# A change to a kernel

A Trainium2 kernel in raw Bass for eight cores. Each change is traced through the code before it is run; then its result is given, and at the end why.

## The inputs

The reference program's inputs, by name, type and shape, before any split over the cores:

~~~text
L0_attn_x: float32 [8, 2048, 1024]
L0_attn_time_decay: float32 [1024]
L0_attn_time_first: float32 [1024]
L0_attn_time_mix_k: float32 [1, 1, 1024]
L0_attn_time_mix_v: float32 [1, 1, 1024]
L0_attn_time_mix_r: float32 [1, 1, 1024]
L0_attn_W_k: float32 [1024, 1024]
L0_attn_W_v: float32 [1024, 1024]
L0_attn_W_r: float32 [1024, 1024]
L0_attn_W_o: float32 [1024, 1024]
L0_ffn_wqkv: float32 [2, 1024, 1536]
L0_ffn_q_scale: float32 [2, 64]
L0_ffn_k_scale: float32 [2, 64]
L0_ffn_wo: float32 [2, 512, 1024]
L0_ffn_ln_g: float32 [2, 1024]
L0_ffn_ln_b: float32 [2, 1024]
L0_ffn_w1: float32 [2, 1024, 5460]
L0_ffn_b1: float32 [2, 5460]
L0_ffn_w2: float32 [2, 2730, 1024]
L0_ffn_b2: float32 [2, 1024]
~~~

## The kernel

This version passes the check below. Parts that the changes do not touch are left out, as marked.

~~~python
import math
import numpy as np
from contextlib import ExitStack
import concourse.bass as bass
import concourse.mybir as mybir
from concourse.bass_utils import run_bass_kernel_spmd
F32 = mybir.dt.float32
BF16 = mybir.dt.bfloat16
AF = mybir.ActivationFunctionType
ALU = mybir.AluOpType
AX = mybir.AxisListType
T = 2048
D = 1024
# ... lines 14 to 22 left out
FT = 512
NF = T // FT
NT = T // 128
NPS = 4 * NF
# ... lines 27 to 74 left out
        self.sem = sem
# ... lines 76 to 78 left out
    def tick(self, *name):
        self.n += 1
        if name:
            self.table[name] = self.n
        return 1
    def at(self, *name):
        return self.table.get(name, 1) if self.dry else self.table[name]
# ... lines 86 to 92 left out
def build(nc):
# ... lines 94 to 116 left out
    with es:
        sem = lambda nm: es.enter_context(nc.semaphore(nm))
        pe_done, dve_done, act_done, pool_done = (
            Done(sem("pe_done")), Done(sem("dve_done")),
            Done(sem("act_done")), Done(sem("pool_done")))
# ... lines 122 to 152 left out
        def smw(nm):
            o, w = SMALL_OFF[nm]
            return SMW[:, o:o + w]
# ... lines 156 to 189 left out
        NU = fsb("NU", [128, CH], F32)
# ... lines 191 to 255 left out
        class Ffn:
            def __init__(self, l):
# ... lines 258 to 265 left out
                self.HB = bsb("HB", [128, CH, FT], BF16)
# ... lines 267 to 279 left out
                self.TP = [ps(f"tp{i}", 1024, BF16) for i in range(2)]
                pb.close()
        A, F = [], []
        for l in range(2):
            A.append(Attn(l))
            F.append(Ffn(l))
# ... lines 286 to 333 left out
        def out_pe(pe, g):
# ... lines 335 to 338 left out
            elif g == 13:
# ... lines 340 to 404 left out
        def qkv_pe(pe, l, n, w):
            R = A[l]
            if w == 0:
                pe.wait_ge(dve_done.sem, dve_done.at("hq", l, n, 1))
                if n == 1 and l:
                    pe.wait_ge(act_done.sem, act_done.at("gelu", 0, NF - 1, NJ - 1))
                    pe.wait_ge(dve_done.sem, dve_done.at("ys", 0, NF - 1, 3, 1))
# ... lines 412 to 414 left out
                elif n > 2:
# ... lines 416 to 426 left out
        def score_pe(pe, l, n, hp):
# ... lines 428 to 441 left out
            elif hp == 1:
# ... lines 443 to 445 left out
            elif hp == 2:
# ... lines 447 to 476 left out
        def ptr_pe(pe, l, n, hp, h):
# ... lines 478 to 483 left out
            elif u:
# ... lines 485 to 491 left out
            i.then_inc(pe_done.sem, pe_done.tick("tp", l, n, hp, h))
# ... lines 493 to 545 left out
        def attn_pe(pe, l):
            R = A[l]
            for n in range(3):
                if l == 0:
                    if n == 0:
                        pe.wait_ge(dve_done.sem, dve_done.at("dd", NPS - 1))
                    elif n == 1:
# ... lines 553 to 560 left out
                    qkv_pe(pe, l, n, w)
            pe.wait_ge(pool_done.sem, pool_done.at("qn", l, 0))
            qk_tr(pe, R.ptr()[:, 0:512], R.QKB[:, 0, 0:512])
            qk_tr(pe, R.ptr()[:, 512:1024], R.QKB[:, 0, 512:1024]
                  ).then_inc(pe_done.sem, pe_done.tick("qkt", l, 0))
            score_pe(pe, l, 0, 0)
            for n in range(NT):
                ahead = n + 2 < NT
                if ahead:
                    qkv_pe(pe, l, n + 2, 0)
                score_pe(pe, l, n, 1)
                ptr_pe(pe, l, n, 0, 0)
                if n:
                    pv_pe(pe, l, n - 1, 3)
                ptr_pe(pe, l, n, 0, 1)
                if ahead:
                    qkv_pe(pe, l, n + 2, 1)
                    qkv_pe(pe, l, n + 2, 2)
                if n:
                    ot_pe(pe, l, n - 1)
                pv_pe(pe, l, n, 0)
                ptr_pe(pe, l, n, 1, 0)
                if n:
                    wo_pe(pe, l, n - 1, 0)
                if n + 1 < NT:
                    qkt_pe(pe, l, n + 1)
                score_pe(pe, l, n, 2)
                ptr_pe(pe, l, n, 1, 1)
                if n:
                    wo_pe(pe, l, n - 1, 1)
                score_pe(pe, l, n, 3)
                ptr_pe(pe, l, n, 2, 0)
                pv_pe(pe, l, n, 1)
                ptr_pe(pe, l, n, 2, 1)
                if n + 1 < NT:
                    score_pe(pe, l, n + 1, 0)
                ptr_pe(pe, l, n, 3, 0)
                pv_pe(pe, l, n, 2)
                if n + 1 == NT:
                    zt_pe(pe, l, 0, 0)
                ptr_pe(pe, l, n, 3, 1)
            pv_pe(pe, l, NT - 1, 3)
            zt_pe(pe, l, 0, 1)
            ot_pe(pe, l, NT - 1)
            wo_pe(pe, l, NT - 1, 0)
            wo_pe(pe, l, NT - 1, 1)
        def tp(l, fb, p, half):
            if fb:
                return F[l].TP[half][:]
            return A[l].bank((0, 1, 2, 5)[2 * p + half]).bitcast(BF16)
        def zt_pe(pe, l, fb, p):
            R = F[l]
            pe.wait_ge(dve_done.sem, dve_done.at("zn", l, fb, 2 * p + 1))
            for half in range(2):
                if fb == 0:
# ... lines 616 to 623 stand in the diff
                        i = pe.transpose(
                            tp(l, fb, p, half)[:, cc * 256 + tt * 128:
                                               cc * 256 + tt * 128 + 128],
                            R.ZN[:, 2 * p + tt, c * 128:c * 128 + 128], cbf("ident"))
                i.then_inc(pe_done.sem, pe_done.tick("zt", l, fb, p, half))
# ... lines 629 to 635 stand in the diff
                        pe.wait_ge(dve_done.sem, dve_done.at("ya", l, NT - 1, 1))
                    if fb == 0 and j % 4 == 0:
                        pe.wait_ge(w1_in[l][j // 4], 16)
                    if fb or j >= 2:
                        pe.wait_ge(dve_done.sem,
                                   dve_done.at("hact", l, fb, j - 2) if j >= 2
                                   else dve_done.at("hact", l, fb - 1, NJ - 2 + j))
                    for bank, s_ in ((R.BG[jp], 2 * j + 1), (R.BA[jp], 2 * j)):
                        for kc in range(CH):
                            i = pe.matmul(bank[:],
                                          R.W1G[j // 4][:, kc, s_ % 8 * 128:
                                                        s_ % 8 * 128 + 128],
                                          R.HB[:, kc, :], start=(kc == 0),
                                          stop=(kc == CH - 1))
                        i.then_inc(pe_done.sem,
                                   pe_done.tick("w1g" if s_ % 2 else "w1a", l, fb, j))
                if fb == 0:
                    pe.wait_ge(w2_in[l], 96)
                for tc in range(4):
                    if l == 0 and fb == NF - 1 and tc == 3:
                        pe.wait_ge(act_done.sem, act_done.at("gelu", 0, fb, NJ - 2))
                        for n in range(3):
                            hq_pe(pe, 1, n)
                        pe.wait_ge(wa_in[1], 16)
                        for w in range(3):
                            qkv_pe(pe, 1, 0, w)
                    for half in range(2):
                        first = tc == 0 and half == 0
                        if first:
                            pe.wait_ge(dve_done.sem, dve_done.at("hact", l, fb, NJ - 3))
                            if fb:
                                pe.wait_ge(dve_done.sem, dve_done.at("ys", l, fb - 1, 3, 0))
                        elif fb or tc:
                            pe.wait_ge(dve_done.sem,
                                       dve_done.at("ys", l, fb, tc - 1, half) if tc
                                       else dve_done.at("ys", l, fb - 1, 3, 1))
                        for j in range(NJ):
                            if first and j >= NJ - 2:
                                pe.wait_ge(dve_done.sem, dve_done.at("hact", l, fb, j))
                            i = pe.matmul(R.BY[half][:],
                                          R.HACT[:, j, tc * 128:tc * 128 + 128],
# ... lines 677 to 684 stand in the diff
                    v.wait_ge(dve_done.sem, dve_done.n)
                v.bn_stats(BS[:, 6 * h:6 * h + 6], srcs[h]
                           ).then_inc(dve_done.sem, dve_done.tick())
            v.wait_ge(dve_done.sem, dve_done.n)
            v.bn_aggr(MV, BS[:]).then_inc(dve_done.sem, dve_done.tick(*name))
        def ln1_v(v, t):
            v.wait_ge(*xsem(t))
            stats_v(v, BS1, MV1[:, t, 0:2],
                    [xsrc(t)[:, 0:512], xsrc(t)[:, 512:1024]], "m1", t)
        def ln2_v(v, g):
            v.wait_ge(pe_done.sem, pe_done.at("o", g, 1))
            if g >= 2:
                v.wait_ge(act_done.sem, act_done.at("x1", g - 2))
            stats_v(v, BS2, MV2[:, g % 2, 0:2], [po(g)[:, 0:512], po(g)[:, 512:1024]],
                    "m2", g)
        def z_v(v, g):
            v.wait_ge(xb_in[g % 2], 16 * (g // 2 + 1))
            v.wait_ge(act_done.sem, act_done.at("r2", g))
            if g >= 2:
                v.wait_ge(act_done.sem, act_done.at("y0", g - 2))
                v.wait_ge(y0_out[g % 2], 16 * (g // 2))
            else:
                v.wait_ge(act_done.sem, act_done.at("h", 4 + g))
            for h in range(2):
                hs = slice(512 * h, 512 * h + 512)
                v.scalar_tensor_tensor(Z[:, g % 2, hs], po(g)[:, hs], MV2[:, g % 2, 2:3],
                                       XB[:, g % 2, hs], ALU.mult, ALU.add
                                       ).then_inc(dve_done.sem, dve_done.tick("z", g, h))
        def dx_v(v, b):
            v.wait_ge(act_done.sem, act_done.at("ht", 4 * b + 3))
            if b:
                v.wait_ge(pool_done.sem, pool_done.at("hc", b))
                v.wait_ge(act_done.sem, act_done.at("sc", 2, b - 1))
            for q in range(2):
                cs = slice(4 * q, 4 * q + 4)
                v.tensor_tensor(DX[:, cs, :], H[:, b % 2, cs, 2:FT + 2],
                                H[:, b % 2, cs, 1:FT + 1], ALU.subtract
                                ).then_inc(dve_done.sem, dve_done.tick("dx", b, q))
        def mix_v(v, m, b):
            X = (XK, XV, XR)[m]
            if b:
                v.wait_ge(act_done.sem, act_done.at("sc", m, b))
            else:
                v.wait_ge(dve_done.sem, dve_done.at("dx", 0, 0))
                for c in range(CH // 2):
                    v.tensor_scalar(X[:, c, :], DX[:, c, :], TM[:, m, c:c + 1], None,
                                    ALU.mult
                                    ).then_inc(dve_done.sem, dve_done.tick("sv0", m))
            for q in range(2):
                cs = slice(4 * q, 4 * q + 4)
                if b == 0:
                    if q:
                        v.wait_ge(act_done.sem, act_done.at("sc", m, 0))
                    else:
                        v.wait_ge(dve_done.sem, dve_done.at("sv0", m))
# ... lines 740 to 742 left out
        def decay_v(v, ps):
            p = ps % 4
            for j in range(2):
# ... lines 746 to 750 left out
                v.tensor_tensor_scan(PP[:, j, 1:FT + 1],
                                     smw("w")[:, oc:oc + 1].to_broadcast([128, FT]),
# ... lines 753 to 766 left out
            for j in range(2):
                oc = 2 * p + j
                v.tensor_scalar(E1[:, j, :], DD[:, j, :], smw("w")[:, oc:oc + 1], 0.0,
                                ALU.add, ALU.min
                                ).then_inc(dve_done.sem, dve_done.tick("d1", ps, j))
            for j in range(2):
                oc = 2 * p + j
                v.tensor_scalar(DP[:, j, :], DD[:, j, :], smw("w")[:, oc:oc + 1], 0.0,
# ... lines 775 to 830 left out
        def rwkv_v(v):
            v.wait_ge(smw_in, 16)
            v.tensor_scalar(NU[:], smw("u"), -1.0, None, ALU.mult
                            ).then_inc(dve_done.sem, dve_done.tick("nu"))
            for m, nm in enumerate(("tmk", "tmv", "tmr")):
                v.tensor_scalar(TM[:, m, :], smw(nm), 1.0, None, ALU.subtract
# ... lines 837 to 882 left out
        def rope_v(v, l, n, w):
# ... lines 884 to 890 left out
            if w == 0:
                if l and n == 0:
                    v.wait_ge(pe_done.sem, pe_done.at("w2", 0, NF - 1, 3, 1))
# ... lines 894 to 927 left out
        def pt_v(v, l, n, hp):
# ... lines 929 to 931 left out
            v.wait_ge(pe_done.sem, pe_done.at("tp", l, n, hp, 1))
# ... lines 933 to 954 left out
            v.wait_ge(pe_done.sem, pe_done.at("wo", l, n, half))
            yr = R.YR[:, n % 3, half * 512:half * 512 + 512]
            v.tensor_tensor(yr, yr, R.wo(half), ALU.add
                            ).then_inc(dve_done.sem, dve_done.tick("ya", l, n, half))
        def attn_v(v, l):
            for n in range(3):
                if l == 0 or n == 2:
                    hq_v(v, l, n)
                if n < 2:
                    rope_v(v, l, n, 0)
                    rope_v(v, l, n, 1)
                    ss_v(v, l, n)
            max_v(v, l, 0, 0)
            for n in range(NT):
                ahead = n + 2 < NT
                if ahead:
                    rope_v(v, l, n + 2, 0)
                max_v(v, l, n, 1)
                if n + 3 < NT:
                    hqh_v(v, l, n + 3, 0)
                if n:
                    on_v(v, l, n - 1)
                pt_v(v, l, n, 0)
                if ahead:
                    rope_v(v, l, n + 2, 1)
                else:
                    zs_v(v, l, 0, n + 2 - NT)
                if n:
                    ya_v(v, l, n - 1, 0)
                max_v(v, l, n, 2)
                if n + 3 < NT:
                    hqh_v(v, l, n + 3, 1)
                if n:
                    ya_v(v, l, n - 1, 1)
                pt_v(v, l, n, 1)
                max_v(v, l, n, 3)
                pt_v(v, l, n, 2)
                if ahead:
                    ss_v(v, l, n + 2)
                if not ahead:
                    zn_v(v, l, 0, n + 2 - NT)
                if n + 1 < NT:
                    max_v(v, l, n + 1, 0)
                else:
                    hb_v(v, l, 0, 0)
                pt_v(v, l, n, 3)
            on_v(v, l, NT - 1)
            hb_v(v, l, 0, 1)
            ya_v(v, l, NT - 1, 0)
            ya_v(v, l, NT - 1, 1)
        def lnstat_v(v, R, src, k, *name):
            for h in range(2):
                v.wait_ge(dve_done.sem, dve_done.n)
                v.bn_stats(R.BS[:, k, 6 * h:6 * h + 6], src[:, 512 * h:512 * h + 512]
                           ).then_inc(dve_done.sem, dve_done.tick())
# ... lines 1010 to 1018 stand in the diff
            R = F[l]
            v.wait_ge(act_done.sem, act_done.at("zr", l, fb, p))
            if fb:
                v.wait_ge(pe_done.sem, pe_done.at("zt", l, fb - 1, p, 1))
            for k in range(2):
                v.wait_ge(dve_done.sem, dve_done.n)
                v.tensor_scalar(R.ZN[:, 2 * p + k, :], R.YL[:, k, :],
                                R.MV[:, k, 0:1], R.MV[:, k, 2:3],
                                ALU.subtract, ALU.mult
                                ).then_inc(dve_done.sem,
                                           dve_done.tick("zn", l, fb, 2 * p + k))
        def hb_v(v, l, fb, p):
            R = F[l]
            for half in range(2):
                v.wait_ge(pe_done.sem, pe_done.at("zt", l, fb, p, half))
                for cc in range(4):
                    c = half * 4 + cc
                    v.wait_ge(dve_done.sem, dve_done.n)
                    v.tensor_scalar(R.HB[:, c, p * 256:p * 256 + 256],
                                    tp(l, fb, p, half)[:, cc * 256:cc * 256 + 256],
                                    smw(f"lng{l}")[:, c:c + 1],
                                    smw(f"lnb{l}")[:, c:c + 1], ALU.mult, ALU.add
                                    ).then_inc(dve_done.sem,
                                               dve_done.tick("hb", l, fb, p, half))
        def ffn_v(v, l):
            R = F[l]
            for fb in range(NF):
                for j in range(NJ):
                    jp = j % 2
                    v.wait_ge(pe_done.sem, pe_done.at("w1a", l, fb, j))
                    v.wait_ge(act_done.sem, act_done.at("gelu", l, fb, j))
                    v.wait_ge(dve_done.sem, dve_done.n)
                    v.scalar_tensor_tensor(R.HACT[:, j, :], R.BA[jp][:],
                                           smw(f"b1i{l}")[:, 2 * j:2 * j + 1],
# ... lines 1053 to 1062 stand in the diff
                        v.wait_ge(pe_done.sem, pe_done.at("w2", l, fb, tc, half))
                        v.wait_ge(pool_done.sem, pool_done.at("yb2", l, n))
                        v.wait_ge(dve_done.sem, dve_done.n)
                        ys = R.YS[:, n % 3, half * 512:half * 512 + 512]
                        v.tensor_tensor(ys, ys, R.BY[half][:], ALU.add
                                        ).then_inc(dve_done.sem,
                                                   dve_done.tick("ys", l, fb, tc, half))
                    if l == 0 and fb == NF - 1 and tc == 2:
                        hq_v(v, 1, 0)
# ... lines 1072 to 1079 stand in the diff
                        v.tensor_scalar(R.YS[:, n % 3, :], R.YS[:, n % 3, :],
                                        R.MV[:, 2 + n % 2, 0:1],
                                        R.MV[:, 2 + n % 2, 2:3],
                                        ALU.subtract, ALU.mult
                                        ).then_inc(dve_done.sem,
                                                   dve_done.tick("fn", n))
        def rstd1_s(s, MV, ready, *name):
            s.wait_ge(dve_done.sem, ready)
            s.activation(MV[:, 2:3], MV[:, 1:2], AF.Ln, bias=smw("eps")
                         ).then_inc(act_done.sem, act_done.tick())
            s.wait_ge(act_done.sem, act_done.n)
            s.activation(MV[:, 2:3], MV[:, 2:3], AF.Exp, scale=-0.5
                         ).then_inc(act_done.sem, act_done.tick(*name))
        def h_s(s, t):
            rstd1_s(s, MV1[:, t, :], dve_done.at("m1", t), "r1", t)
            s.wait_ge(pool_done.sem, pool_done.at("n1", t))
            if t >= 2:
                s.wait_ge(pe_done.sem, pe_done.at("tr", t - 2))
            s.activation(HT[:, t % 2, :], xsrc(t), AF.Identity,
                         bias=MV1[:, t, 3:4], scale=MV1[:, t, 2:3]
                         ).then_inc(act_done.sem, act_done.tick("h", t))
        def ht_s(s, t):
            b, tc = t // 4, t % 4
            s.wait_ge(pe_done.sem, pe_done.at("tr", t))
            if b >= 2 and tc == 0:
                s.wait_ge(dve_done.sem, dve_done.at("mix", 2, b - 2))
                s.wait_ge(pool_done.sem, pool_done.at("hc", b - 1))
            s.activation(H[:, b % 2, :, 2 + tc * 128:2 + tc * 128 + 128],
                         rot(rot_t(t)).bitcast(BF16).rearrange("p (c n) -> p c n", c=CH),
                         AF.Copy).then_inc(act_done.sem, act_done.tick("ht", t))
        def sc_s(s, m, b):
            X = (XK, XV, XR)[m]
            if b:
                s.wait_ge(pe_done.sem, pe_done.at("kvr"[m], 4 * b - 1, 1))
            for c in range(0 if b else CH // 2, CH):
                s.wait_ge(dve_done.sem, dve_done.at("dx", b, c // 4))
                s.activation(X[:, c, :], DX[:, c, :], AF.Copy, scale=TM[:, m, c:c + 1]
                             ).then_inc(act_done.sem, act_done.tick("sc", m, b))
        def vr_s(s, ps):
            k = ps % 2
            if ps >= 2:
                s.wait_ge(dve_done.sem, dve_done.at("nm", ps - 2))
            for j in range(2):
                s.wait_ge(pe_done.sem, pe_done.at("v", ps, j))
                s.activation(VT[:, k, j, :], rot(rot_v(ps, j)), AF.Copy
                             ).then_inc(act_done.sem, act_done.tick("vt", ps, j))
            if ps >= 2:
                s.wait_ge(dve_done.sem, dve_done.at("wk", ps - 2))
            for j in range(2):
                s.wait_ge(pe_done.sem, pe_done.at("r", ps, j))
                s.activation(RG[:, k, j, :], rot(rot_r(ps, j)), AF.Sigmoid
                             ).then_inc(act_done.sem, act_done.tick("rg", ps, j))
        def sg_s(s, ps):
            p, k = ps % 4, ps % 2
            s.wait_ge(dve_done.sem, dve_done.at("dd", ps))
            for j in range(2):
                oc = 2 * p + j
                s.activation(SG[:, k, j, :], DD[:, j, :], AF.Sigmoid,
                             bias=NU[:, oc:oc + 1]
                             ).then_inc(act_done.sem, act_done.tick("sg", ps, j))
        def e_s(s, ps):
# ... lines 1141 to 1146 left out
            s.activation(E2[:], DP[:], AF.Exp, scale=-1.0
                         ).then_inc(act_done.sem, act_done.tick("e2", ps))
        def rq_s(s, ps):
            s.wait_ge(dve_done.sem, dve_done.at("qd", ps))
            s.activation(QD[:], QD[:], AF.Ln, bias=smw("one9")
# ... lines 1152 to 1155 left out
            s.activation(RQ[:], QD[:], AF.Exp, scale=-1.0
                         ).then_inc(act_done.sem, act_done.tick("rq", ps))
        def y0_s(s, g):
# ... lines 1159 to 1162 left out
            s.activation(ZJ[:], Z[:, g % 2, :], AF.Square, bias=MV3[:, g % 2, 0:1],
# ... lines 1164 to 1166 left out
            s.activation(MV3[:, g % 2, 2:3], MV3[:, g % 2, 1:2], AF.Ln,
                         scale=1.0 / D, bias=smw("eps")
                         ).then_inc(act_done.sem, act_done.tick("l3", g))
            s.wait_ge(act_done.sem, act_done.at("l3", g))
            s.activation(MV3[:, g % 2, 2:3], MV3[:, g % 2, 2:3], AF.Exp, scale=-0.5
# ... lines 1172 to 1174 left out
            s.activation(X1T[:, g % 2, :], Z[:, g % 2, :], AF.Identity,
                         bias=MV2[:, g % 2, 3:4]
# ... lines 1177 to 1179 left out
            s.activation(Z[:, g % 2, :], Z[:, g % 2, :], AF.Identity,
                         bias=MV3[:, g % 2, 3:4], scale=MV3[:, g % 2, 2:3]
# ... lines 1182 to 1222 left out
        def sq_s(s, l, n, w):
            R = A[l]
            s.wait_ge(pe_done.sem, pe_done.at("g" + "qkv"[w], l, n))
            if l and n == 0 and w == 0:
                s.wait_ge(pe_done.sem, pe_done.at("w2", 0, NF - 1, 3, 1))
# ... lines 1228 to 1236 left out
        def rn_s(s, l, n):
# ... lines 1238 to 1244 left out
            s.activation(R.RN[:, n % 4, :], R.RN[:, n % 4, :], AF.Exp, scale=-0.5
# ... lines 1246 to 1261 left out
        def ex_s(s, l, n, hp, h):
# ... lines 1263 to 1266 left out
            if h == 0:
                s.wait_ge(dve_done.sem, dve_done.at("nb", l, n, hp))
                if u >= 2:
                    s.wait_ge(pe_done.sem, pe_done.at("tp", l, (u - 2) // 4, (u - 2) % 4, 1))
# ... lines 1271 to 1274 left out
            s.activation(R.PRB[:, u % 2, h, 0:nk], S[:, 640 * h:640 * h + nk],
                         AF.Exp, bias=R.MX[:, u % 2, h:h + 1],
                         accum_out=R.SM[:, n % 2, 2 * hp + h:2 * hp + h + 1]
                         ).then_inc(act_done.sem, act_done.tick("ex", l, n, hp, h))
        def pt_s(s, l, n, hp):
# ... lines 1280 to 1282 left out
            s.wait_ge(pe_done.sem, pe_done.at("tp", l, n, hp, 0))
            if u >= 2:
                s.wait_ge(pe_done.sem, pe_done.at("pv", l, (u - 2) // 4, (u - 2) % 4))
            s.activation(R.PTB[:, u % 2, 0, 0:nk], R.ptr()[:, 0:nk], AF.Copy
                         ).then_inc(act_done.sem, act_done.tick("pt", l, n, hp, 0))
        def of_s(s, l, n):
            R = A[l]
            s.wait_ge(pe_done.sem, pe_done.at("ot", l, n))
            if n >= 2:
                s.wait_ge(pe_done.sem, pe_done.at("wo", l, n - 2, 1))
            s.activation(R.OF[:, n % 2, :, :],
                         R.ptr()[:, 0:512].rearrange("p (c n) -> p c n", c=4), AF.Copy
                         ).then_inc(act_done.sem, act_done.tick("of", l, n))
        def attn_s(s, l):
            for n in range(2):
                sq_s(s, l, n, 0)
                sq_s(s, l, n, 1)
                vr_s2(s, l, n)
                rn_s(s, l, n)
            qz_s(s, l, 0)
            kr_s(s, l, 0)
            for n in range(NT):
                ahead = n + 2 < NT
                ex_s(s, l, n, 0, 0)
                ex_s(s, l, n, 0, 1)
                if ahead:
                    sq_s(s, l, n + 2, 0)
                pt_s(s, l, n, 0)
                if ahead:
                    sq_s(s, l, n + 2, 1)
                ex_s(s, l, n, 1, 0)
                if n:
                    of_s(s, l, n - 1)
                if ahead:
                    vr_s2(s, l, n + 2)
                ex_s(s, l, n, 1, 1)
                pt_s(s, l, n, 1)
                if n + 1 < NT:
                    qz_s(s, l, n + 1)
                    kr_s(s, l, n + 1)
                ex_s(s, l, n, 2, 0)
                ex_s(s, l, n, 2, 1)
                if not ahead:
                    p = n + 2 - NT
                    rstd_s(s, F[l], 0, 2, dve_done.at("zv", l, 0, 2 * p + 1),
                           "zr", l, 0, p)
                pt_s(s, l, n, 2)
                ex_s(s, l, n, 3, 0)
                ex_s(s, l, n, 3, 1)
                if ahead:
                    rn_s(s, l, n + 2)
                pt_s(s, l, n, 3)
            of_s(s, l, NT - 1)
        def rstd_s(s, R, k, w, ready, *name):
            s.wait_ge(dve_done.sem, ready)
            s.wait_ge(act_done.sem, act_done.n)
            s.activation(R.MV[:, k:k + w, 2:3], R.MV[:, k:k + w, 1:2], AF.Ln,
                         bias=smw("eps")).then_inc(act_done.sem, act_done.tick())
# ... lines 1341 to 1346 stand in the diff
                for j in range(NJ):
                    jp = j % 2
                    s.wait_ge(pe_done.sem, pe_done.at("w1g", l, fb, j))
                    if fb or j >= 2:
                        s.wait_ge(dve_done.sem,
                                  dve_done.at("hact", l, fb, j - 2) if j >= 2
                                  else dve_done.at("hact", l, fb - 1, NJ - 2 + j))
                    s.wait_ge(act_done.sem, act_done.n)
                    s.activation(R.GE[:, jp, :], R.BG[jp][:], AF.Gelu,
# ... lines 1356 to 1368 stand in the diff
                            ).then_inc(pool_done.sem, pool_done.tick(*name))
        def nz_g(g, q):
            g.wait_ge(dve_done.sem, dve_done.at("m1", q))
            g.wait_ge(pool_done.sem, pool_done.at("n2", q))
            if q >= 2:
                g.wait_ge(act_done.sem, act_done.at("y0", q - 2))
            g.tensor_tensor(MV3[:, q % 2, 0:1], MV2[:, q % 2, 3:4], MV1[:, q, 0:1],
                            ALU.subtract
                            ).then_inc(pool_done.sem, pool_done.tick("nz", q))
        def n3_g(g, q):
            g.wait_ge(act_done.sem, act_done.at("r3", q))
            g.tensor_tensor(MV3[:, q % 2, 3:4], MV3[:, q % 2, 0:1], MV3[:, q % 2, 2:3],
                            ALU.mult
                            ).then_inc(pool_done.sem, pool_done.tick("n3", q))
        def n1_g(g, t):
            if t >= 2:
                g.wait_ge(act_done.sem, act_done.at("h", t - 2))
            negmean_g(g, MV1[:, t, :], act_done.at("r1", t), "n1", t)
        def carry_g(g, ps):
            p = ps % 4
            cs = slice(2 * p, 2 * p + 2)
            if ps:
                g.wait_ge(dve_done.sem, dve_done.at("dd", ps - 1))
            g.tensor_copy(PP[:, :, 0:1], CPP[:, cs].unsqueeze(2)
                          ).then_inc(pool_done.sem, pool_done.tick("pi", ps))
            g.wait_ge(dve_done.sem, dve_done.at("pp", ps, 1))
            g.wait_ge(pool_done.sem, pool_done.at("pi", ps))
            g.tensor_copy(CPP[:, cs].unsqueeze(2), PP[:, :, FT:FT + 1]
                          ).then_inc(pool_done.sem, pool_done.tick("po", ps))
            if ps:
                g.wait_ge(dve_done.sem, dve_done.at("nm", ps - 1))
            g.tensor_copy(BB[:, :, 1:2], CBB[:, cs].unsqueeze(2)
                          ).then_inc(pool_done.sem, pool_done.tick("bi", ps))
            g.tensor_copy(AA[:, :, 1:2], CAA[:, cs].unsqueeze(2)
                          ).then_inc(pool_done.sem, pool_done.tick("ai", ps))
        def carry2_g(g, ps):
            cs = slice(2 * (ps % 4), 2 * (ps % 4) + 2)
            g.wait_ge(dve_done.sem, dve_done.at("bb", ps, 1))
            g.wait_ge(pool_done.sem, pool_done.at("ai", ps))
            g.tensor_copy(CBB[:, cs].unsqueeze(2), BB[:, :, FT + 1:FT + 2]
                          ).then_inc(pool_done.sem, pool_done.tick("bq", ps))
            g.wait_ge(dve_done.sem, dve_done.at("aa", ps, 1))
            g.tensor_copy(CAA[:, cs].unsqueeze(2), AA[:, :, FT + 1:FT + 2]
                          ).then_inc(pool_done.sem, pool_done.tick("bo", ps))
        def half_g(g, W, src, done, h):
            if h == 0 and W is WK:
                g.wait_ge(xb_in[1], 16)
            g.dma_start(out=W[:, :, 512 * h:512 * h + 512],
                        in_=src.rearrange("(c p) o -> p c o", p=128)
                        [:, :, 512 * h:512 * h + 512]).then_inc(done[h], 16)
        def front_g(g):
            g.dma_start(out=CBF[:], in_=cstbf_h[:, 0:ncres]).then_inc(cbf_in, 16)
            g.memset(QD[0:1, :, :], 0.0).then_inc(pool_done.sem, pool_done.tick("zrow"))
            g.memset(CPP[:], -1.0e38).then_inc(pool_done.sem, pool_done.tick())
            g.memset(CBB[:], 0.0).then_inc(pool_done.sem, pool_done.tick())
# ... lines 1424 to 1441 left out
            for ps in range(NPS + 6):
# ... lines 1443 to 1461 left out
                elif ps == NPS:
                    g.wait_ge(pe_done.sem, pe_done.at("r", NPS - 1, 1))
                    g.wait_ge(dve_done.sem, dve_done.at("mix", 2, NF - 1))
                    wa_g(g, 0)
                elif ps == NPS + 1:
# ... lines 1467 to 1470 left out
                elif ps <= NPS + 3:
# ... lines 1472 to 1534 left out
        def attn_g(g, l):
            R = A[l]
            if l:
                for n in range(4):
                    yt_g(g, l, n)
                g.wait_ge(pe_done.sem, pe_done.at("w2", 0, NF - 1, 3, 1))
# ... lines 1541 to 1568 left out
        def w1_g(g, l, i):
            je = min(4 * i + 4, NJ)
            g.dma_start(out=F[l].W1G[i][:],
# ... lines 1572 to 1574 left out
        def yb2_g(g, l, n):
            R = F[l]
# ... lines 1577 to 1579 left out
        def fo_g(g, m):
            R = F[1]
# ... lines 1582 to 1586 left out
        def ffn_g(g, l):
            R = F[l]
# ... lines 1589 to 1597 left out
            for n in range(4 * NF):
                if l == 0 and n == 4 * NF - 4:
                    g.wait_ge(pe_done.sem, pe_done.at("w1a", 0, NF - 1, NJ - 1))
# ... lines 1601 to 1603 left out
                if n + 2 < 4 * NF:
                    yb2_g(g, l, n + 2)
            if l == 1:
                fo_g(g, 4 * NF - 1)
# ... lines 1608 to 1663 left out
        def attn_y(y, l):
            R = A[l]
            if l:
                y.wait_ge(pe_done.sem, pe_done.at("w2", 0, NF - 1, 3, 1))
                wait_stores(y, yf_out[0], 4 * NF)
            for n in range(3):
                yr_y(y, l, n)
            for n in range(NT):
                if n % 4 == 3 and n // 4 + 2 < NF:
                    rt_y(y, l, n // 4 + 2)
                if n == NT - 3:
                    yl_y(y, l, 0, 0, 2)
                elif n == NT - 2:
                    yl_y(y, l, 0, 2, 4)
                y.wait_ge(dve_done.sem, dve_done.at("ya", l, n, 1))
                y.dma_start(out=yb_h[1 + n * 128:1 + n * 128 + 128, :],
                            in_=R.YR[:, n % 3, :]
                            ).then_inc(ya_out[l][n % 3], 16)
                if n + 3 < NT:
                    yr_y(y, l, n + 3)
        def yl_y(y, l, fb, t0=0, t1=4):
            R = F[l]
            for tc in range(t0, t1):
                n = 4 * fb + tc
                r0 = n * 128
                if n == 0:
                    y.wait_ge(zero_out, 32)
                    y.wait_ge(dve_done.sem, dve_done.at("t2", l, NT - 1, 1))
                if fb == 0:
                    y.wait_ge(ya_out[l][n % 3], 16 * (n // 3 + 1))
                if n >= 2:
                    y.wait_ge(dve_done.sem, dve_done.at(
                        "zn", l, fb if tc >= 2 else fb - 1, (tc - 2) % 4))
                y.dma_start(out=R.YL[:, tc % 2, 0:512],
                            in_=yb_h[1 + r0:1 + r0 + 128, 0:512]
                            ).then_inc(yl_in[l][tc % 2], 16)
                y.dma_start(out=R.YL[:, tc % 2, 512:1024],
                            in_=yb_h[r0:r0 + 128, 512:1024]
                            ).then_inc(yl_in[l][tc % 2], 16)
        def ys_y(y, l, n):
            R = F[l]
            if n >= 3:
                y.wait_ge(yf_out[l][n % 3], 16 * (n // 3))
            y.dma_start(out=R.YS[:, n % 3, :], in_=yb_h[1 + n * 128:1 + n * 128 + 128, :]
                        ).then_inc(ys_in[l][n % 3], 16)
            if l == 1:
                if n >= 2:
                    y.wait_ge(pool_done.sem, pool_done.at("fo", n - 2))
                y.dma_start(out=R.X1[:, n % 2, :], in_=x1_h[n * 128:n * 128 + 128, :]
                            ).then_inc(x1_in[n % 2], 16)
        def ffn_y(y, l):
            R = F[l]
            y.wait_ge(pe_done.sem, pe_done.at("wo", l, NT - 1, 1))
            wait_stores(y, ya_out[l], 4 * NF)
            y.dma_start(out=R.B2[:], in_=b2r_h[l:l + 1, :].to_broadcast([128, D])
                        ).then_inc(b2_in[l], 16)
            ys_y(y, l, 0)
# ... lines 1721 to 1729 stand in the diff
                        y.wait_ge(dve_done.sem, dve_done.at("ys", l, fb, tc, 1))
                        y.dma_start(out=ya_h[1 + n * 128:1 + n * 128 + 128, :],
                                    in_=R.YS[:, n % 3, :]
                                    ).then_inc(yf_out[l][n % 3], 16)
                        if n == 4 * NF - 4:
                            y.wait_ge(pe_done.sem, pe_done.at("w1a", 0, NF - 1, NJ - 1))
                            tables_y(y, 1)
                    else:
                        y.wait_ge(pool_done.sem, pool_done.at("fo", n))
                        y.dma_start(out=out_h[n * 128:n * 128 + 128, :],
                                    in_=R.YS[:, n % 3, :]
                                    ).then_inc(yf_out[l][n % 3], 16)
            if l == 1:
                wait_stores(y, yf_out[1], 4 * NF)
        def tensor_program(pe):
            rwkv_pe(pe)
            for l in range(2):
                attn_pe(pe, l)
                ffn_pe(pe, l)
        def vector_program(v):
            rwkv_v(v)
            for l in range(2):
                attn_v(v, l)
                ffn_v(v, l)
        def scalar_program(s):
            rwkv_s(s)
            for l in range(2):
                attn_s(s, l)
                ffn_s(s, l)
        def gpsimd_program(g):
            front_g(g)
            for l in range(2):
                attn_g(g, l)
                ffn_g(g, l)
        def sync_program(y):
            front_y(y)
            for l in range(2):
                attn_y(y, l)
                ffn_y(y, l)
        dry = Dry()
        for program in (tensor_program, vector_program, scalar_program,
                        gpsimd_program, sync_program):
            program(dry)
        for e in ENGINES:
            e.n = 0
            e.dry = False
        with nc.Block() as block:
            block.tensor(tensor_program)
            block.vector(vector_program)
            block.scalar(scalar_program)
            block.gpsimd(gpsimd_program)
            block.sync(sync_program)
    return nc
SMALL_SEGS = [("eps", 1), ("one9", 1),
              ("w", 8), ("u", 8), ("tmk", 8), ("tmv", 8), ("tmr", 8),
              ("lng0", 8), ("lnb0", 8), ("lng1", 8), ("lnb1", 8),
              ("b1i0", NSLOT), ("b1i1", NSLOT)]
# ... lines 1787 to 1794 left out
def _small_params(inp):
# ... lines 1796 to 1806 left out
    for l in range(2):
        put(f"lng{l}", _feat(inp["L0_ffn_ln_g"][l]))
        put(f"lnb{l}", _feat(inp["L0_ffn_ln_b"][l]))
# ... lines 1810 to 1818 left out
def _prep_weights(inp):
# ... lines 1820 to 1825 left out
    qs, ks = inp["L0_ffn_q_scale"], inp["L0_ffn_k_scale"]
    d["qks"] = np.ascontiguousarray(
        np.concatenate([qs, ks, np.roll(qs, 32, 1), np.roll(ks, 32, 1)], 1),
# ... lines 1829 to 1861 left out
~~~

## The check

Each version is built for the chip and then run in the instruction-level simulator with its race detector on. The run must end, and the outputs must be finite and agree with the reference within bounds. A version can fail by a data race, a semaphore race, a deadlock, NaN or inf, wrong values, a read of memory that it has not written, or a refusal by the build. The simulator fills memory that was never written with NaN and refuses most reads of bytes that still belong to an earlier tile.

## Change 1, to the kernel above

~~~diff
--- before.py
+++ after.py
@@ -616,8 +616,8 @@
                     pe.wait_ge(act_done.sem,
                                act_done.at("ex", l, NT - 1, 3 if p and half else 2, 1))
                 elif fb > 1 or p:
-                    pe.wait_ge(dve_done.sem,
-                               dve_done.at("hb", l, fb if p else fb - 1, 1 - p, half))
+                    pe.wait_ge(act_done.sem,
+                               act_done.at("hb", l, fb if p else fb - 1, 1 - p, half))
                 for tt in range(2):
                     for cc in range(4):
                         c = half * 4 + cc
@@ -629,7 +629,10 @@
         def ffn_pe(pe, l):
             R = F[l]
             for fb in range(NF):
-                pe.wait_ge(dve_done.sem, dve_done.at("hb", l, fb, 1, 1))
+                if fb:
+                    pe.wait_ge(act_done.sem, act_done.at("hb", l, fb, 1, 1))
+                else:
+                    pe.wait_ge(dve_done.sem, dve_done.at("hb", l, 0, 1, 1))
                 for j in range(NJ):
                     jp = j % 2
                     if fb == 0 and j == 1:
@@ -677,8 +680,8 @@
                                           R.W2P[:, j, half * 512:half * 512 + 512],
                                           start=(j == 0), stop=(j == NJ - 1))
                         i.then_inc(pe_done.sem, pe_done.tick("w2", l, fb, tc, half))
-                    if tc < 2 and fb + 1 < NF:
-                        zt_pe(pe, l, fb + 1, tc)
+                    if tc in (0, 2) and fb + 1 < NF:
+                        zt_pe(pe, l, fb + 1, tc // 2)
         def stats_v(v, BS, MV, srcs, *name):
             for h in range(2):
                 if dve_done.n:
@@ -1010,9 +1013,9 @@
             v.wait_ge(dve_done.sem, dve_done.n)
             v.bn_aggr(R.MV[:, k, 0:2], R.BS[:, k, :]
                       ).then_inc(dve_done.sem, dve_done.tick(*name))
-        def zs_v(v, l, fb, p):
+        def zs_v(v, l, fb, p, ks=(0, 1)):
             R = F[l]
-            for k in range(2):
+            for k in ks:
                 v.wait_ge(yl_in[l][k], 32 * (2 * fb + p + 1))
                 lnstat_v(v, R, R.YL[:, k, :], k, "zv", l, fb, 2 * p + k)
         def zn_v(v, l, fb, p):
@@ -1053,10 +1056,10 @@
                                            R.GE[:, jp, :], ALU.add, ALU.mult
                                            ).then_inc(dve_done.sem,
                                                       dve_done.tick("hact", l, fb, j))
-                    if fb + 1 < NF and j in (7, 15):
-                        zs_v(v, l, fb + 1, j // 8)
-                    if fb + 1 < NF and j in (9, 17):
-                        zn_v(v, l, fb + 1, j // 8 - 1)
+                    if fb + 1 < NF and j in (13, 15):
+                        zs_v(v, l, fb + 1, 0, (j // 2 - 6,))
+                if fb + 1 < NF:
+                    zn_v(v, l, fb + 1, 0)
                 for tc in range(4):
                     n = 4 * fb + tc
                     for half in range(2):
@@ -1072,8 +1075,11 @@
                         hq_v(v, 1, 1)
                     if l == 1:
                         lnstat_v(v, R, R.YS[:, n % 3, :], 2 + n % 2, "fv", n)
-                    if tc < 2 and fb + 1 < NF:
-                        hb_v(v, l, fb + 1, tc)
+                    if fb + 1 < NF:
+                        if tc == 0:
+                            zs_v(v, l, fb + 1, 1)
+                        elif tc == 1:
+                            zn_v(v, l, fb + 1, 1)
                     if l == 1:
                         v.wait_ge(act_done.sem, act_done.at("fr", n))
                         v.wait_ge(dve_done.sem, dve_done.n)
@@ -1341,6 +1347,18 @@
             s.wait_ge(act_done.sem, act_done.n)
             s.activation(R.MV[:, k:k + w, 2:3], R.MV[:, k:k + w, 2:3], AF.Exp,
                          scale=-0.5).then_inc(act_done.sem, act_done.tick(*name))
+        def hb_s(s, l, fb, p):
+            R = F[l]
+            for half in range(2):
+                s.wait_ge(pe_done.sem, pe_done.at("zt", l, fb, p, half))
+                for cc in range(4):
+                    c = half * 4 + cc
+                    s.activation(R.HB[:, c, p * 256:p * 256 + 256],
+                                 tp(l, fb, p, half)[:, cc * 256:cc * 256 + 256],
+                                 AF.Identity, scale=smw(f"lng{l}")[:, c:c + 1],
+                                 bias=smw(f"lnb{l}")[:, c:c + 1]
+                                 ).then_inc(act_done.sem,
+                                            act_done.tick("hb", l, fb, p, half))
         def ffn_s(s, l):
             R = F[l]
             for fb in range(NF):
@@ -1356,13 +1374,20 @@
                                  bias=smw(f"b1i{l}")[:, 2 * j + 1:2 * j + 2]
                                  ).then_inc(act_done.sem,
                                             act_done.tick("gelu", l, fb, j))
-                    if fb + 1 < NF and j in (7, 15):
-                        p = j // 8
-                        rstd_s(s, R, 0, 2, dve_done.at("zv", l, fb + 1, 2 * p + 1),
-                               "zr", l, fb + 1, p)
-                for tc in range(4 if l == 1 else 0):
+                if fb + 1 < NF:
+                    rstd_s(s, R, 0, 2, dve_done.at("zv", l, fb + 1, 1),
+                           "zr", l, fb + 1, 0)
+                for tc in range(4):
                     n = 4 * fb + tc
-                    rstd_s(s, R, 2 + n % 2, 1, dve_done.at("fv", n), "fr", n)
+                    if l == 1:
+                        rstd_s(s, R, 2 + n % 2, 1, dve_done.at("fv", n), "fr", n)
+                    if fb + 1 < NF:
+                        if tc == 0:
+                            hb_s(s, l, fb + 1, 0)
+                            rstd_s(s, R, 0, 2, dve_done.at("zv", l, fb + 1, 3),
+                                   "zr", l, fb + 1, 1)
+                        elif tc == 2:
+                            hb_s(s, l, fb + 1, 1)
         def negmean_g(g, MV, ready, *name):
             g.wait_ge(act_done.sem, ready)
             g.tensor_scalar(MV[:, 3:4], MV[:, 0:1], MV[:, 2:3], -1.0, ALU.mult, ALU.mult
@@ -1721,9 +1746,11 @@
             ys_y(y, l, 1)
             for fb in range(NF):
                 if fb + 1 < NF:
-                    yl_y(y, l, fb + 1)
+                    yl_y(y, l, fb + 1, 0, 2)
                 for tc in range(4):
                     n = 4 * fb + tc
+                    if tc == 0 and fb + 1 < NF:
+                        yl_y(y, l, fb + 1, 2, 4)
                     if n + 2 < 4 * NF:
                         ys_y(y, l, n + 2)
                     if l == 0:
~~~

### Trace

1. The hunks in order.
 - zt_pe: the guard on the `TP` banks moves from `dve_done` "hb" to `act_done` "hb".
 - ffn_pe head: for fb>0 it waits act "hb", and for fb=0 dve "hb".
 - ffn_pe tail: `zt_pe(fb+1, p)` moves from tc 0,1 to tc 0,2.
 - zs_v: takes `ks`, which selects YL, BS and MV slots.
 - ffn_v j loop: zs p=0 runs at j=13 (k=0) and j=15 (k=1), and zn p=0 follows the loop.
 - ffn_v tc loop: hb_v goes, zs p=1 runs at tc 0 and zn p=1 at tc 1.
 - hb_s: new on ScalarE, reads `TP`, writes `HB`.
 - ffn_s: "zr" p=0 after the loop, hb p=0 and "zr" p=1 at tc 0, hb p=1 at tc 2.
 - ffn_y: YL loads split into tc 0,1 early and tc 2,3 at the first tc trip.

2. Names in zt_pe. Does every `act_done.at("hb", ...)` have a producer? fb=0 takes the "ex" branch. fb=1, p=0 takes no wait; p=1 needs act hb(1,0,half). fb=2, p=0 needs hb(1,1,half); fb=3, p=1 needs hb(3,0,half). `hb_s(s, l, fb + 1, ·)` ticks fb 1, 2 and 3, both p, both halves (NF=2048/512=4). The name is ticked four times per half, and `self.table[name] = self.n` keeps the last, cc=3, so a wait covers all four reads. For fb=0, `dve_done.at("hb", l, 0, 1, 1)` still comes from hb_v in attn_v. Each printed name resolves.

3. PSUM. `TP` is two tiles of 1024 bf16, 2 KiB each, so one bank per half. ScalarE reads TP[0] after `pe_done.at("zt", l, fb, p, 0)` while TensorE may be writing TP[1], another bank. The next write of TP[0] waits act hb of the same half. The Trainium skill's PSUM page makes a same-bank overlap of two engines a collision; here each handover between writer and reader has a wait in both directions. fb=1, p=0 has no wait, but it sits after w2 of tc 0 as it did before, and its previous reader set is unchanged by the move: fb=0 reads go through A banks in hb_v, whose completion ffn_pe awaited.

4. Is a later bank user exposed, now that the reader is ScalarE? At l=0, fb=3, tc=3 TensorE runs hq_pe and qkv_pe of layer 1. Before the w1 matmuls of fb=3 it waited act hb(0,3,1,1), the last read of TP, so whichever bank those use, the reads are over. Closed.

5. `HB`. Can hb_s overwrite HB while w1 of fb still reads it? Gelu of the last j waits "w1g", while "w1a" follows it. But hb_s waits "zt" of fb+1, p, whose tick is after w1a and after w2 of tc 0. The skill's TensorE page says matmuls start and complete in program order, so that count implies w1a is done. For fb+1, w1 waits act hb(fb+1,1,1), later in ScalarE order than hb(fb+1,0,·), and ScalarE is strict FIFO. First write at fb=1 over hb_v's fb=0 data: TensorE had awaited dve hb before w1. Both directions hold.

6. Operands of hb_s: bf16 PSUM input, 256 columns, `AF.Identity` with [128,1] scale and bias, bf16 SBUF output. pt_s already reads bf16 PSUM, and h_s uses Identity with both pointers. It computes tp*g+b, the same as the DVE mult, add. SMW is loaded and already read by ScalarE as "eps". Legal.

7. Split of zs_v. j=13: 13//2-6=0, j=15: 15//2-6=1; the old code used j=17, so NJ exceeds both. The wait for fb+1=1, p=0, k is 32*(2+0+1)=96. Each slot gets 32 per tile: fb=0 gives 64, tile tc=0 of fb=1 gives 96. For p=1 it is 128, from tc=2. For fb+1=3, p=1: 32*8=256, the final total. Loads on a slot are separated by zn, which follows the zs wait, so 96 cannot be met by the later pair. Correct counts.

8. YL and MV reuse. The load of tc=2 waits zn(fb+1,0), and tc=3 waits zn(fb+1,1); these are the last reads of slots 0 and 1. tc=0 waits zn(fb,2). MV[:,0:2]: zs p=1 rewrites mean and variance at tc 0, after zn p=0 on the same queue, and lnstat_v waits `dve_done.n`. zn p=0 waited "zr" p=0, so ScalarE's read is done as well. ScalarE's "zr" p=1 write of column 2 waits zv(fb+1,3), issued after those zn ticks. ZN rewrites wait `zt(fb, p, 1)` of the previous block. No access is left open.

9. Deadlock, fb=0 of l=1. Sync issues yl tc 0,1 for fb=1, needing zn(0,2) and zn(0,3), done in attention. Then at tc 0 it stops on zn(1,0), which needs zv(1,1), ScalarE's "zr" after its j loop, and DVE past its j loop. That j loop needs w1, gelu and yl 0,1 only; YS 0 and 1 were already requested. DVE zn p=0 then completes, sync issues yl 2,3, then `ys_y(2)`.

10. ys_y(2) waits "fo"(0), which needs DVE "fn" 0, which stands after zs p=1, which needs yl 2,3. Cycle? The `yl_y(y, l, fb + 1, 2, 4)` line precedes `ys_y(y, l, n + 2)`, so the data is already requested. Had the order been reversed it would lock. ScalarE at tc 0: "fr" 0 needs fv 0, before zs p=1 on DVE; hb p=0 needs zt(1,0), which needs zn(1,1), already made; then "zr" p=1 needs zv(1,3).

11. DVE tc 1: ys waits w2 of tc 1, which needs ys of tc 0; then zn p=1 needs "zr" p=1, behind hb p=0, available; then "fr" 1. TensorE tc 2: w2 needs ys of tc 1, then zt p=1 needs zn(1,3) and act hb(1,0,half), both earlier. ScalarE tc 2: "fr" 2 needs ys 2 through w2 of tc 2, issued before zt; then hb p=1. DVE's tc 2 depends on "fr" 2, not hb p=1. w1 of fb=1 then gets hb(1,1,1). Middle blocks repeat this. fb=3 skips all added parts. At l=0 the "fr" steps vanish and only the chain above remains.

12. Left-out lines might name dve "hb" for fb>0; none printed does. The riskiest point is sync's stop in ys_y, closed by the yl_y line standing ahead of it; next is ScalarE overwriting HB, closed by the "zt" wait. No fault was found, so the forecast is that the version runs to the end with matching values.

Verdict before the run: it passes the check (chance of passing: 88 in 100).

### Result

The version passed the check.

## Why change 1 passed

A near version deadlocked:

~~~text
DeadlockException: Deadlock detected!
simulate(): machine quiescent with 5 timeline(s) still parked — deadlock:
  Core 0: DVE waits for SP, SP waits for PL, PL waits for DVE.
  Core 0: DVE is stuck at I-16378 (EventSemaphore, just before kernel.py:1011): yl10_in (Sem172) is 96 and must be >= 128. SP I-21955 (DMACopy, kernel.py:1722) would add 16, but comes 3 instructions after I-21952, where SP is stuck; 9 more instructions would add to it.
[cut]
~~~

From that version to this one:

~~~diff
--- before.py
+++ after.py
@@ -1750,8 +1750,8 @@
                 for tc in range(4):
                     n = 4 * fb + tc
+                    if tc == 0 and fb + 1 < NF:
+                        yl_y(y, l, fb + 1, 2, 4)
                     if n + 2 < 4 * NF:
                         ys_y(y, l, n + 2)
-                    if tc == 0 and fb + 1 < NF:
-                        yl_y(y, l, fb + 1, 2, 4)
                     if l == 0:
                         y.wait_ge(dve_done.sem, dve_done.at("ys", l, fb, tc, 1))
~~~

The place most easily broken is the sync queue in `ffn_y`. The change leaves only YL tiles 0 and 1 of the next block ahead of the loop and brings tiles 2 and 3 in at the first trip. In layer 1, `ys_y(y, l, n + 2)` at n=0 waits for `pool_done.at("fo", n - 2)`, that is "fo" 0. The message has Pool waiting for VectorE, so Pool's "fo" 0 most likely waits on VectorE's "fn" 0 (the body of `fo_g` is left out). "fn" 0 stands after `zs_v(v, l, fb + 1, 1)` on the vector queue, and that call waits for `yl_in[l][k]` to reach 128.

What keeps it right is `yl_y(y, l, fb + 1, 2, 4)` placed before `ys_y(y, l, n + 2)`: the loads of both tiles are issued before sync can block on "fo" 0.

The near version has the two in the other order. Its message shows the ring: DVE waits for SP, SP for PL, PL for DVE, with `yl10_in` at 96 and needing 128. 96 is three tiles of 32 in slot 0 (two from block 0, one from block 1); the fourth load sits behind the stuck instruction. The rule comes from the code's order and the message: a queue blocked at a wait issues nothing after it.

On a chip. No chip run of this version is shown, and a pass in the simulator leaves that open.

The trace in hindsight. The forecast was right. Steps 9 and 10 decided it: they found sync's stop on "fo"(0) and said "Had the order been reversed it would lock", which the near version's run shows. The counts 96, 128 and 256 in step 7 recompute. Step 5's "after w1a and after w2 of tc 0" is true for both p: the p=1 "zt" follows w2 of tc 2, which is later still on the same queue. Step 10's link from "fo" to "fn" rested on the left-out body of `fo_g`; the message's PL waiting for DVE supports it. Step 12's doubt about left-out users of dve "hb" is settled for the simulator by the pass.

To carry over. When loads on an in-order queue are split and part is moved into a loop, check each wait already in that loop: if it depends, through other engines, on the moved loads, they must be issued before it.
